# A change to a kernel

A Trainium2 kernel in raw Bass. Each change is traced through the code before it is run; then its result is given, and at the end why.

## The inputs

From the reference program:

~~~python
kernel_name = 'mk_flamingo_gated_d1_seqx_r8_f0e491'
~~~

The reference program's inputs, by name, type and shape:

~~~text
x: float32 [4, 256, 256]
ctx_512: float32 [4, 256, 64]
g_xattn: float32 [1]
g_ffn: float32 [1]
L0_xattn_q_norm_w: float32 [256]
L0_xattn_k_norm_w: float32 [64]
L0_xattn_w_out: float32 [256, 256]
L0_ffn_wq: float32 [256, 2048]
L0_ffn_bq: float32 [2048]
L0_ffn_wk: float32 [256, 2048]
L0_ffn_bk: float32 [2048]
L0_ffn_wv: float32 [256, 2048]
L0_ffn_bv: float32 [2048]
L0_ffn_wo: float32 [2048, 256]
L0_ffn_bo: float32 [256]
L0_ffn_ln1_w: float32 [256]
L0_ffn_ln1_b: float32 [256]
L0_ffn_ln2_w: float32 [256]
L0_ffn_ln2_b: float32 [256]
L0_ffn_w_gate: float32 [256, 4]
L0_ffn_we1: float32 [4, 256, 256]
L0_ffn_be1: float32 [4, 256]
L0_ffn_we2: float32 [4, 256, 256]
L0_ffn_be2: float32 [4, 256]
~~~

## The kernel

This version passes the check below. Parts that the changes do not touch are left out, as marked.

~~~python
from contextlib import ExitStack
import numpy as np
import concourse.bass as bass
from concourse import mybir
F32 = mybir.dt.float32
F32R = mybir.dt.float32r
BF16 = mybir.dt.bfloat16
I32 = mybir.dt.int32
U16 = mybir.dt.uint16
ALU = mybir.AluOpType
ACT = mybir.ActivationFunctionType
AX = mybir.AxisListType
P = 128
B, S, D = 4, 256, 256
NT = B * S // P
KT = D // P
# ... lines 17 to 21 left out
H, HD = 16, 128
NP = H // 2
U = 2 * B
NU = NP * U
LEAD = 6
E, I, IT = 4, 256, 2
NE = E * IT
WE_CUT = (KT * E * I + NE * D) // NP
# ... lines 30 to 32 left out
C_ID, C_MASK, C_XCOS, C_XSIN, C_RCOSQ, C_RSINQ, C_RCOSK, C_RSINK, C_TIE = 0, 128, 384, 416, 448, 704, 960, 1216, 1472
# ... lines 34 to 37 left out
def build_kernel(nc, x, ctx_in, cst, cols, rows, bv, wqkv, wo, w_out_t, w_gate, be2, we, out):
    with ExitStack() as stack:
# ... lines 40 to 45 left out
        x_sb = sb("x_sb", [P, NT, D])
# ... lines 47 to 54 left out
        w_out_sb = sb("w_out_sb", [P, KT, D])
        w_gate_sb = sb("w_gate_sb", [P, KT, 32])
        yacc = sb("yacc", [P, NT, D])
# ... lines 58 to 61 left out
        small = sb("small", [P, 160])
        stg = sb("stg", [P, 3, KT, 256])
        stgo = sb("stgo", [P, 2, D])
# ... lines 65 to 67 left out
        wvH = sb("wvH", [P, KT, 256], F32R)
        wvL = sb("wvL", [P, KT, 256], F32R)
        woH = sb("woH", [P, 2, D], F32R)
        woL = sb("woL", [P, 2, D], F32R)
# ... lines 72 to 89 left out
        oL = o_parts[:, 1, :].rearrange("p (m r n) -> p m r n", m=2, r=2)
        weH = sb("weH", [P, 4096], F32R)
        weL = sb("weL", [P, 4096], F32R)
        stge = sb("stge", [P, WE_CUT])
        we1H = weH[:, 0:2048].rearrange("p (k n) -> p k n", k=KT)
        we1L = weL[:, 0:2048].rearrange("p (k n) -> p k n", k=KT)
        we2H = weH[:, 2048:4096].rearrange("p (e n) -> p e n", e=NE)
        we2L = weL[:, 2048:4096].rearrange("p (e n) -> p e n", e=NE)
        G = sb("G", [P, 2, 512])
# ... lines 99 to 105 stand in the diff
        qpack = q_room[:, :].bitcast(BF16).rearrange("p (x t h s d) -> p x t h s d", x=2, t=2, h=8, s=XS)
        kT = yacc[:, :, :].rearrange("p t n -> p (t n)").bitcast(BF16).rearrange("p (b g n) -> p b g n", b=B, g=XG)
        qT = qk_room[:, :, :].rearrange("p a n -> p (a n)").bitcast(BF16).rearrange("p (x t h n) -> p x t h n", x=2, t=2, h=8)
        v_slots = room[:, 0:NT * XG * VP].rearrange("p (n d) -> p n d", d=VP)
        oT = V[:, 0:2, :]
        WC = sb("WC", [P, 2, 2, P])
        WS = sb("WS", [P, 2, 2, P])
        qf, qf2, qr = G[:, 0, 0:256], G[:, 0, 256:512], G[:, 1, 0:256]
        on = sb("on", [P, 2, D])
# ... lines 115 to 122 left out
        squares = nh[:, 0, 0:64]
        hT = sm[:, :, :].rearrange("p a n -> p (a n)")[:, 0:512].rearrange("p (k n) -> p k n", k=KT)
        bank = [ps(f"bank{n}") for n in range(8)]
        S_B = bank[0:2]
        PT_B = bank[2:4]
        O_B = bank[4:6]
        ident = cst_sb[:, C_ID:C_ID + P]
        ident_bf = bf_sb[:, 0:P]
        mask_bf = bf_sb[:, P:2 * P]
        names = """d_x0 d_x1 d_x2 d_x3 d_ctx d_cst d_ident d_rope d_cols d_rows d_bv d_wout d_small d_wqkv d_wo d_we d_sw0 d_sw1 d_sw2 d_sw3 d_out
        bf_ready dve_seq pool_seq ssk_done k_scale q_table wtab_ready va_ready qn_ready q_parts qpack_ready kpack_ready q_first_pe q_first q0_part q0_late q0_ready k0_part k0_ready
        m6_pe m7_pe m6_free m7_free s_pe s_max st_pe s_exp pv_pe oT_ready o_pe o_done tanh_done
# ... lines 135 to 141 stand in the diff
        x_v = x.rearrange("b (t p) d -> p (b t) d", p=P)
        ctx_v = ctx_in.rearrange("b (t p) d -> p (b t) d", p=P)
        out_v = out.rearrange("b (t p) d -> p (b t) d", p=P)
        def piece(k):
            g, j = divmod(k, 3)
            return (g, 0, [4 * g + n for n in range(4)]) if j == 0 else (g, 1, [4 * g + 2 * (j - 1) + n for n in range(2)])
        def prob_slot(m, z):
            return probs[:, 3 * (m % 2) + z, :]
        M6, M7 = [("Q", 0, 0, 0)], [("K", 0), ("K", 1), ("K", 2)]
# ... lines 151 to 175 left out
        def unrolled_steps(step):
            for T in range(NU + 6):
                step(*divmod(T, U))
        def unit(i, j, lag):
            if not isinstance(i, int):
                return True
            return 0 <= U * i + j - lag < NU
# ... lines 183 to 188 left out
        def value_bank(j):
            return bank[2 + j % 2]
        h2T = qk_room[:, :, :].rearrange("p a n -> p (a n)").rearrange("p (k n) -> p k n", k=KT)
        second_nh = (nh, on)
        def output_bank(m):
            return bank[5 if isinstance(m, int) and m == NU // 2 - 1 else 7]
        def first_bank(n):
            return bank[n]
        def out_bank(m, hf):
            return bank[(6, 2)[m % 2] + hf]
        bank_bf = [bank[n][:, :].bitcast(BF16) for n in (6, 7)]
# ... lines 200 to 202 left out
        def _(sp):
            for b in range(B):
                sp.dma_start(x_sb[:, 2 * b:2 * b + 2, :], x_v[:, 2 * b:2 * b + 2, :]).then_inc(s[f"d_x{b}"], 16)
                if b == 0:
                    sp.dma_start(cst_sb[:, C_MASK + P:C_RCOSQ], cst[:, C_MASK + P:C_RCOSQ]).then_inc(s["d_cst"], 16)
                    sp.dma_start(cst_sb[:, C_ID:C_ID + P], cst[:, C_ID:C_ID + P]).then_inc(s["d_ident"], 16)
                    sp.wait_ge(s["d_x0"], 16)
                    sp.wait_ge(s["d_rows"], 16)
            sp.wait_ge(s["d_ctx"], 32)
            sp.dma_start(cols_sb[:, :], cols).then_inc(s["d_cols"], 16)
            sp.dma_start(cst_sb[:, C_MASK:C_MASK + P], cst[:, C_MASK:C_MASK + P]).then_inc(s["d_rope"], 16)
            sp.dma_start(cst_sb[:, C_RCOSQ:C_END], cst[:, C_RCOSQ:C_END]).then_inc(s["d_rope"], 16)
            sp.dma_start(stg[:, :, :, :], wqkv[0]).then_inc(s["d_wqkv"], 16)
            sp.dma_start(stgo[:, :, :], wo[0]).then_inc(s["d_wo"], 16)
            sp.dma_start(w_out_sb[:, :, :], w_out_t).then_inc(s["d_wout"], 16)
            sp.dma_start(stge[:, :], we[0]).then_inc(s["d_we"], 16)
            sp.wait_ge(s["gate_zero"], 1)
            sp.dma_start(w_gate_sb[:, :, 0:E], w_gate).then_inc(s["d_small"], 16)
            sp.dma_start(bv_cols[:, :], bv.rearrange("o (h d) -> d (o h)", d=HD), allow_slow_non_contiguous=True).then_inc(s["d_bv"], 16)
            sp.wait_ge(s["wv_ready"], 1)
            sp.wait_ge(s["wqk_ready"], 4)
            sp.dma_start(stg[:, :, :, :], wqkv[1]).then_inc(s["d_wqkv"], 16)
            sp.wait_ge(s["wo_ready"], 1)
            sp.dma_start(stgo[:, :, :], wo[1]).then_inc(s["d_wo"], 16)
            def swap(n, q):
                sp.wait_ge(s["chunk_sin"], n + 1)
                sp.dma_start(qk_sw[q][0:64, :], qk_t[q][64:128, :]).then_inc(s[f"d_sw{q}"], 16)
                sp.dma_start(qk_sw[q][64:128, :], qk_t[q][0:64, :]).then_inc(s[f"d_sw{q}"], 16)
            for n in range(LEAD):
                swap(n, n % 4)
            def step(i, j):
                if unit(i, j, -LEAD):
                    swap(U * i + j + LEAD, (j + LEAD) % 4)
                if unit(i, j, 1):
                    sp.wait_ge(s["b_split"], U * i + j)
                    if unit(i, j, 5):
                        sp.wait_ge(s["b_merge"], U * i + j - 4)
                    sp.dma_start_transpose(turned[:, (j - 1) % 4, :, :], halves[:, 1 - j % 2, :, :].rearrange("p h n -> p (h n)")).then_inc(s[f"d_pt{1 - j % 2}"], 16)
# ... lines 241 to 249 stand in the diff
        def _(pool):
            seq = [0]
            def link(ins):
                seq[0] += 1
                ins.then_inc(s["pool_seq"], 1)
                pool.wait_ge(s["pool_seq"], seq[0])
            pool.memset(w_gate_sb[:, :, :], 0.0).then_inc(s["gate_zero"], 1)
            link(pool.memset(room[:, 0:NT * XG * VP], 0.0))
# ... lines 258 to 260 left out
            for t in range(2):
                def table(col, heads):
                    return cst_sb[:, col + t * XD:col + (t + 1) * XD].unsqueeze(1).to_broadcast([P, heads, XD])
# ... lines 264 to 269 left out
            def q_tables(X):
                for t in range(2):
                    c = cst_sb[:, C_XCOS + t * XD:C_XCOS + (t + 1) * XD].unsqueeze(1).to_broadcast([P, 8, XD])
                    sn = cst_sb[:, C_XSIN + t * XD:C_XSIN + (t + 1) * XD].unsqueeze(1).to_broadcast([P, 8, XD])
# ... lines 274 to 279 left out
            def prep(b, X):
# ... lines 281 to 285 left out
                elif b:
# ... lines 287 to 296 left out
                link(pool.tensor_tensor(qf[:, :], qf[:, :], qf2[:, :], ALU.add))
# ... lines 298 to 301 left out
                link(pool.tensor_tensor(r, f, part[:, :, 0, :], ALU.subtract))
                link(pool.tensor_copy(part[:, :, 3, :], r))
                link(pool.tensor_tensor(r, r, part[:, :, 3, :], ALU.subtract))
                pool.tensor_copy(part[:, :, 6, :], r).then_inc(s["q_parts"], 1)
                pool.wait_ge(s["q_parts"], 2 * b + X + 1)
            def keys(b):
# ... lines 308 to 315 left out
                link(pool.tensor_tensor(kf, kf, kf2, ALU.add))
                pool.wait_ge(s["k_scale"], 1 if b == 0 else 2)
                link(pool.tensor_tensor(both(kr), both(kf), small[:, k_scale(b):k_scale(b) + 2].unsqueeze(2).to_broadcast([P, 2, 64]), ALU.mult))
                part = kpack[:, 8 * b:8 * (b + 1), :, :]
                for m in range(3):
# ... lines 321 to 326 left out
                    if m < 2:
                        link(pool.tensor_tensor(heads(kr), heads(kr), part[:, :, m, :], ALU.subtract))
# ... lines 329 to 338 left out
            cut = slice(P, 2 * P)
# ... lines 340 to 345 left out
            link(pool.tensor_tensor(first_qf[:, cut], first_qf[:, cut], first_qf2[:, cut], ALU.add))
            part = qpack[:, 0, 1, :, :, :]
            for m in range(2):
                pool.tensor_copy(part[:, :, 3 * m, :], r if m else f).then_inc(s["q0_late"], 1)
                pool.wait_ge(s["q0_late"], m + 1)
                link(pool.tensor_tensor(r, r if m else f, part[:, :, 3 * m, :], ALU.subtract))
            pool.tensor_copy(part[:, :, 6, :], r).then_inc(s["q_parts"], 1)
            q_tables(1)
            def low_qk(c, p):
# ... lines 355 to 358 left out
                pool.tensor_tensor(wqkL[:, c], stg[:, k, :, r * HD:(r + 1) * HD], wqkH[:, c].bitcast(F32),
                                   ALU.subtract).then_inc(s["wqk_ready"], 1)
            def low_v(p):
                pool.wait_ge(s["wv_half"], p + 1)
                pool.tensor_tensor(wvL[:, :, :], stg[:, W_V, :, :], wvH[:, :, :].bitcast(F32), ALU.subtract).then_inc(s["wv_ready"], 1)
            def low_o(p):
                pool.wait_ge(s["wo_half"], p + 1)
                pool.tensor_tensor(woL[:, :, :], stgo[:, :, :], woH[:, :, :].bitcast(F32), ALU.subtract).then_inc(s["wo_ready"], 1)
# ... lines 367 to 383 left out
            for c in range(4):
                r, k = divmod(c, 2)
                pool.tensor_copy(wqkH[:, c], stg[:, k, :, r * HD:(r + 1) * HD]).then_inc(s["wqk_half"], 1)
                low_qk(c, 0)
            pool.tensor_copy(wvH[:, :, :], stg[:, W_V, :, :]).then_inc(s["wv_half"], 1)
# ... lines 389 to 392 left out
            def hidden_low(b):
# ... lines 394 to 397 left out
                cut = slice(256 * b, 256 * (b + 1))
                parts = slice(0, KT if b < B - 1 else 1)
                pool.tensor_tensor(hL[:, parts, cut], hT[:, parts, :], hH[:, parts, cut].bitcast(F32), ALU.subtract).then_inc(s["h_ready"], 1)
                y = yacc[:, 2 * b:2 * b + 2, :]
                if b < B - 1:
                    pool.wait_ge(s["res_ready"], b + 1)
                else:
                    for t in range(2):
                        n = 2 * b + t
                        pool.tensor_scalar(yacc[:, n, :], x_sb[:, n, :], mv[:, n, 0:1], small[:, 116 + t:117 + t], ALU.subtract, ALU.mult).then_inc(s["res_ready"], 1)
                    pool.wait_ge(s["res_ready"], B + 1)
                pool.tensor_tensor(y, y, rows_sb[:, R_BO:R_BO + D].unsqueeze(1).to_broadcast([P, 2, D]), ALU.add).then_inc(s["yacc_init"], 1)
            def rope_add(n, sw_count, q, c, g):
# ... lines 411 to 413 left out
                pool.tensor_tensor(v, v, qk_sw[q], ALU.subtract).then_inc(s["rope_done"], 1)
# ... lines 415 to 434 left out
            def step(i, j):
# ... lines 436 to 444 left out
                if more and j < 4:
                    if i:
                        low_qk(j, i + 1)
                    elif 1 <= j < 3:
# ... lines 449 to 455 left out
                if j == 7 and not (isinstance(i, int) and i >= NP):
                    pool.wait_ge(s["we_half"], i + 1)
                    cut = bass.ds(WE_CUT * i, WE_CUT)
                    pool.tensor_tensor(weL[:, cut], stge[:, :], weH[:, cut].bitcast(F32), ALU.subtract).then_inc(s["we_ready"], 1)
# ... lines 460 to 465 left out
            def hidden_low2(b):
                pool.wait_ge(s["c_hH"], b + 1)
                cut = slice(256 * b, 256 * (b + 1))
                pool.tensor_tensor(hL[:, :, cut], h2T[:, :, cut], hH[:, :, cut].bitcast(F32), ALU.subtract).then_inc(s["c_h"], 1)
            def middle_low(n):
                pool.wait_ge(s["c_gH"], n + 1)
                pool.tensor_tensor(GL[:, (n // 2) % 2, n % 2, :], G[:, n % 2, :], GH[:, (n // 2) % 2, n % 2, :].bitcast(F32),
                                   ALU.subtract).then_inc(s["c_gL"], 1)
            hidden_low2(0)
            hidden_low2(1)
            for n in range(2 * NE):
# ... lines 477 to 480 left out
        def _(act):
            act.dma_start(rows_sb[:, 0:R_BO], rows[:, 0:R_BO].to_broadcast([P, R_BO])).then_inc(s["d_rows"], 16)
# ... lines 483 to 485 left out
            def square(t):
                if t:
                    act.wait_ge(s["ssk_done"], t)
                act.activation(squares, ctx_sb[:, t, :], ACT.Square, accum_out=small[:, 8 + t:9 + t]).then_inc(s["ssk_done"], 1)
# ... lines 490 to 492 left out
            act.activation(ident_bf, ident, ACT.Copy).then_inc(s["bf_ready"], 1)
            act.wait_ge(s["d_cst"], 16)
            act.activation(mask_bf, cst_sb[:, C_MASK + P:C_MASK + 2 * P], ACT.Copy, scale=-1.0).then_inc(s["bf_ready"], 1)
# ... lines 496 to 499 left out
            act.dma_start(rows_sb[:, R_BO:R_END], rows[:, R_BO:R_END].to_broadcast([P, R_END - R_BO])).then_inc(s["d_rows"], 16)
# ... lines 501 to 506 left out
            def o_evac(b):
                act.wait_ge(s["m6_pe"], m6["OT", b] + 1)
                act.activation(onT[:, :, :, :].rearrange("p k t n -> p (k t n)"), bank[6][:, :], ACT.Copy).then_inc(s["m6_free"], 1)
            def hidden_t(b):
                act.wait_ge(s["m7_pe"], m7["NT", b] + 1)
                act.wait_ge(s["h_ready"], b)
                for k in range(KT):
                    ins = act.activation(hT[:, k, :], bank[7][:, 256 * k:256 * (k + 1)], ACT.Identity, bias=cols_sb[:, B_L1B + k:B_L1B + k + 1],
                                         scale=cols_sb[:, B_L1W + k:B_L1W + k + 1])
                    ins.then_inc(s["hT_done"], 1)
                act.wait_ge(s["hT_done"], KT)
                act.memzero(small[:, 110:111]).then_inc(s["m7_free"], 1)
# ... lines 519 to 522 left out
            def oT_evac(m):
# ... lines 524 to 526 left out
                act.activation(oT[:, m % 2, :], bank[4][:, 0:256], ACT.Copy).then_inc(s["oT_ready"], 1)
            def x_exp(p):
# ... lines 529 to 532 left out
                act.activation(prob_slot(m, z), PT_B[p % 2][:, :], ACT.Exp).then_inc(s["s_exp"], 1)
            def pack(b, X):
                act.wait_ge(s["q_parts"], 2 * b + X + 1)
                v = qpack[:, X, :, :, :, :].rearrange("p t h s d -> p (t h) s d")
                for m, (a, e) in enumerate(((1, 3), (4, 6), (7, 8))):
                    ins = act.activation(v[:, :, a:e, :], v[:, :, 3 * m:3 * m + 1, :].to_broadcast([P, 16, e - a, XD]), ACT.Copy)
                ins.then_inc(s["qpack_ready"], 1)
            def q_slots(X, t):
                t0, t1 = (0, 2) if t is None else (t, t + 1)
                v = qpack[:, X, t0:t1, :, :, :].rearrange("p t h s d -> p (t h) s d")
                for m, (a, e) in enumerate(((1, 3), (4, 6), (7, 8))):
                    if X == 0 and t == 0:
                        act.wait_ge(s["q0_part"], m + 1)
                    elif X == 0:
                        act.wait_ge(s["q0_late" if m < 2 else "q_parts"], (1, 2, 1)[m])
                    ins = act.activation(v[:, :, a:e, :], v[:, :, 3 * m:3 * m + 1, :].to_broadcast([P, 8 * (t1 - t0), e - a, XD]), ACT.Copy)
# ... lines 549 to 563 left out
            act.activation(small[:, 96:98], rows_sb[:, R_GX:R_GX + 2], ACT.Tanh).then_inc(s["tanh_done"], 1)
# ... lines 565 to 589 left out
            def last_h_high():
                cut = slice(256 * (B - 1), 256 * B)
# ... lines 592 to 595 left out
            def v_out(m, b):
                act.wait_ge(s["v_pe"], m + 1)
                act.activation(V[:, 2 * b:2 * b + 2, :].rearrange("p t n -> p (t n)"), bank[6][:, :], ACT.Copy).then_inc(s["v_ready"], 1)
            def high_qk(i, c):
# ... lines 600 to 603 left out
                act.activation(wqkH[:, c], stg[:, k, :, r * HD:(r + 1) * HD], ACT.Copy).then_inc(s["wqk_half"], 1)
            def high_v(i):
                act.wait_ge(s["v_pe"], 4 * i + 4)
                act.activation(wvH[:, :, :], stg[:, W_V, :, :], ACT.Copy).then_inc(s["wv_half"], 1)
# ... lines 608 to 615 left out
            def step(i, j):
# ... lines 617 to 625 left out
                if unit(i, j, 0):
# ... lines 627 to 629 left out
                    for t in range(2):
                        a, e = ((0, P), (P, 3 * P))[t]
                        ins = act.activation(PR[:, q, a:e], sm[:, q, a:e], ACT.Exp, bias=nm[:, q, t:t + 1], scale=-1.0,
# ... lines 633 to 644 left out
                if more and j < 4:
                    if i if isinstance(i, int) else True:
                        high_qk(i, j)
                    elif j < 2:
# ... lines 649 to 664 left out
                if j == 6 and not (isinstance(i, int) and i >= NP - 2):
                    act.wait_ge(s["wqk_ready"], 4 * (i + 2))
                    act.wait_ge(s["wv_ready"], i + 2)
                    act.dma_start(stg[:, :, :, :], wqkv[bass.ds(i + 2, 1)].rearrange("a p w k n -> (a p) w k n")).then_inc(s["d_wqkv"], 16)
            steps(act, step, 2)
            def hidden_high2(b):
                act.wait_ge(s["c_hT"], b + 1)
                act.activation(hH[:, :, 256 * b:256 * (b + 1)], h2T[:, :, 256 * b:256 * (b + 1)], ACT.Copy).then_inc(s["c_hH"], 1)
            hidden_high2(0)
            hidden_high2(1)
            act.wait_ge(s["b_wo"], NU // 2)
            for n in range(2 * NE):
                if n in (2, 4):
                    hidden_high2(1 + n // 2)
# ... lines 679 to 686 stand in the diff
                    act.wait_ge(s["c_gL"], n - 1)
                act.activation(G[:, n % 2, :], bank[n % 2][:, :], ACT.Gelu,
                               bias=cols_sb[:, B_BE1 + m:B_BE1 + m + 1]).then_inc(s["c_gelu"], 1)
                act.wait_ge(s["c_gelu"], n + 1)
                if n >= 4:
                    act.wait_ge(s["c_exp_pe"], 2 * (n // 2 - 1))
                act.activation(GH[:, (n // 2) % 2, n % 2, :], G[:, n % 2, :], ACT.Copy).then_inc(s["c_gH"], 1)
        @block.vector
        def _(dve):
            seq = [0]
            def link(ins):
                seq[0] += 1
                ins.then_inc(s["dve_seq"], 1)
                dve.wait_ge(s["dve_seq"], seq[0])
            def rsqrt_seed(v, y, h):
                dve.tensor_scalar(y.bitcast(I32), v.bitcast(I32), -0.5, RSQRT_SEED, ALU.mult, ALU.add)
                link(dve.tensor_scalar(h, v, -0.5, None, ALU.mult))
            def rsqrt_step(h, y, t, n):
# ... lines 705 to 711 left out
                link(dve.scalar_tensor_tensor(y, t, 1.5, y, ALU.add, ALU.mult))
            SM = lambda a, n: small[:, a:a + n]
            q_scale = lambda n: 32 + n if n < 2 else 52 + n
            def spread(first, last):
                for t in range(first, last):
                    if t % 2 == 0:
                        dve.wait_ge(s[f"d_x{t // 2}"], 16)
                    ins = dve.bn_stats(bnst[:, t, :], x_sb[:, t, :])
# ... lines 720 to 726 left out
            dve.tensor_scalar(SM(16, 2), mv[:, 0:2, 1], 1.0 + EPS, EPS * EPS, ALU.mult, ALU.add)
            dve.wait_ge(s["ssk_done"], 2)
            link(dve.tensor_scalar(SM(18, 2), SM(8, 2), XD / 64, XD * EPS, ALU.mult, ALU.add))
# ... lines 730 to 732 left out
            dve.memset(small[:, 110:111], 0.0).then_inc(s["k_scale"], 1)
            def norm_q(b):
                if b >= 2:
                    dve.wait_ge(s["q_parts"], 2 * (b - 1))
                for t in range(2):
                    n = 2 * b + t
                    ins = dve.tensor_scalar(qn[:, b % 2, t, :], x_sb[:, n, :], mv[:, n, 0:1], small[:, q_scale(n):q_scale(n) + 1], ALU.subtract, ALU.mult)
# ... lines 740 to 746 left out
            cut = slice(0, P)
# ... lines 748 to 753 left out
            link(dve.tensor_tensor(first_qf[:, cut], first_qf[:, cut], first_qf2[:, cut], ALU.add))
            part = qpack[:, 0, 0, :, :, :]
            for m in range(3):
                dve.tensor_copy(part[:, :, 3 * m, :], r if m else f).then_inc(s["q0_part"], 1)
                dve.wait_ge(s["q0_part"], m + 1)
                if m < 2:
                    link(dve.tensor_tensor(r, r if m else f, part[:, :, 3 * m, :], ALU.subtract))
# ... lines 761 to 764 left out
            dve.tensor_scalar(SM(48, 6), SM(10, 6), XD / 64, XD * EPS, ALU.mult, ALU.add)
            link(dve.tensor_scalar(SM(42, 6), mv[:, 2:NT, 1], 1.0 + EPS, EPS * EPS, ALU.mult, ALU.add))
            rsqrt_seed(SM(42, 12), SM(54, 12), SM(70, 12))
            def norm_out(m):
# ... lines 769 to 772 left out
                o = bank[5][:, 0:256].rearrange("p (t h d) -> p t h d", t=2, h=4)
                r = rden[:, m % 2, :, :]
                dve.reciprocal(r.unsqueeze(3), o[:, :, :, XD:XD + 1]).then_inc(s["o_done"], 1)
                dve.wait_ge(s["o_done"], 2 * m + 1)
                ins = dve.tensor_tensor(on[:, :, 64 * g:64 * (g + 1)].rearrange("p t (h d) -> p t h d", d=XD), o[:, :, :, 0:XD],
                                        r.unsqueeze(3).to_broadcast([P, 2, 4, XD]), ALU.mult)
                ins.then_inc(s["o_done"], 1)
            def residual(b, phase):
                v, y, h, w = SM(112, 4), SM(116, 4), SM(120, 4), SM(136, 4)
                xb = x_sb[:, 2 * b:2 * b + 2, :]
                if phase == 0:
                    dve.wait_ge(s["m7_pe"], m7["PJ", b] + 1)
                    dve.wait_ge(s["tanh_done"], 1)
                    ins = dve.scalar_tensor_tensor(xb.rearrange("p t n -> p (t n)"), bank[7][:, :], small[:, 96:97],
                                                   xb.rearrange("p t n -> p (t n)"), ALU.mult, ALU.add)
                    ins.then_inc(s["m7_free"], 1)
                if phase == 1:
                    dve.wait_ge(s["m7_free"], m7["PJ", b] + 1)
                    for t in range(2):
                        ins = dve.bn_stats(bnst[:, t, :], x_sb[:, 2 * b + t, :])
# ... lines 793 to 796 left out
                if phase == 2:
                    dve.tensor_scalar(v[:, 0:2], mv[:, 2 * b:2 * b + 2, 1], EPS, None, ALU.add)
                    link(dve.tensor_scalar(v[:, 2:4], mv[:, 2 * b:2 * b + 2, 1], 1.0 + EPS, EPS * EPS, ALU.mult, ALU.add))
# ... lines 800 to 802 left out
                if phase == 5:
                    if b:
                        dve.wait_ge(s["m7_pe"], m7["NT", b - 1] + 1)
                    for t in range(2):
                        n = 2 * b + t
                        ins = dve.tensor_scalar(nh[:, t, :], x_sb[:, n, :], mv[:, n, 0:1], y[:, 2 + t:3 + t], ALU.subtract, ALU.mult)
                    ins.then_inc(s["nh_ready"], 1)
                    if b < B - 1:
                        for t in range(2):
                            n = 2 * b + t
                            ins = dve.tensor_scalar(yacc[:, n, :], x_sb[:, n, :], mv[:, n, 0:1], y[:, t:t + 1], ALU.subtract, ALU.mult)
                        ins.then_inc(s["res_ready"], 1)
            def affine(b, dst, bank_n, w, bias):
                for k in range(KT):
                    ins = dve.tensor_scalar(dst[:, k, :], bank[bank_n][:, 256 * k:256 * (k + 1)], cols_sb[:, w + k:w + k + 1],
                                            cols_sb[:, bias + k:bias + k + 1], ALU.mult, ALU.add)
                return ins
            def hidden_t(b):
# ... lines 821 to 828 left out
                dve.memset(small[:, 110:111], 0.0).then_inc(s["hT_ready"], 1)
            def x_max(p):
# ... lines 831 to 837 left out
                dve.tensor_reduce(nxm[:, m % 3, a:a + len(heads)], S_B[p % 2][:, :].rearrange("p (h n) -> p h n", h=len(heads)),
                                  AX.X, ALU.max, negate=True).then_inc(s["s_max"], 1)
            for p in range(NPX + VLAG):
# ... lines 841 to 848 left out
                if p == 2:
                    dve.memset(small[:, 110:111], 0.0).then_inc(s["k_scale"], 1)
# ... lines 851 to 862 left out
            def rope_part(out, source, c, col):
                return dve.scalar_tensor_tensor(out.rearrange("p (b t) -> p b t", b=2), source[:, :].rearrange("p (b t) -> p b t", b=2),
                                                qk_bias[:, c:c + 1], cst_sb[:, col:col + 256].unsqueeze(1).to_broadcast([P, 2, 256]),
                                                ALU.add, ALU.mult)
# ... lines 867 to 873 left out
            groups = (slice(0, 512), slice(512, 1024))
# ... lines 875 to 886 left out
            for k in range(KT):
                dve.tensor_scalar(hT[:, k, :], bank[7][:, 256 * k:256 * (k + 1)], cols_sb[:, B_L1W + k:B_L1W + k + 1],
                                  cols_sb[:, B_L1B + k:B_L1B + k + 1], ALU.mult, ALU.add).then_inc(s["hT_half" if k == 0 else "m7_free"], 1)
            dve.wait_ge(s["hH_ready"], B)
            tail = slice(256 * (B - 1), 256 * B)
            dve.tensor_tensor(hL[:, 1, tail], hT[:, 1, :], hH[:, 1, tail].bitcast(F32), ALU.subtract).then_inc(s["hL_half"], 1)
            rope(2)
            rope(3)
            def second_norm(b, phase, batches=1):
                n = 2 * batches
                v, y, h, w = SM(112, n), SM(116, n), SM(120, n), SM(136, n)
                if phase == 0:
                    dve.wait_ge(s["b_yadd"], NU // 2 - B + b + batches)
                    for t in range(n):
                        ins = dve.bn_stats(bnst[:, t, :], yacc[:, 2 * b + t, :])
# ... lines 902 to 905 left out
                if phase == 1:
                    link(dve.tensor_scalar(v, mv[:, 2 * b:2 * b + n, 1], EPS, None, ALU.add))
# ... lines 908 to 910 left out
                if phase == 5:
                    for t in range(n):
                        if b + t // 2 >= 2 and t % 2 == 0:
                            dve.wait_ge(s["c_tr"], b + t // 2 - 1)
                        ins = dve.tensor_scalar(second_nh[(b + t // 2) % 2][:, t % 2, :], yacc[:, 2 * b + t, :], mv[:, 2 * b + t, 0:1],
                                                y[:, t:t + 1], ALU.subtract, ALU.mult)
                        if t % 2:
                            ins.then_inc(s["c_nh"], 1)
            def second_t(b):
                dve.wait_ge(s["c_tr"], b + 1)
                affine(b, h2T[:, :, 256 * b:256 * (b + 1)], 4, B_L2W, B_L2B).then_inc(s["c_hT"], 1)
            def o_low(i, j):
                dve.wait_ge(s["b_oH"], U * i + j - 3)
                h = oH[:, ((j - 4) // 2) % 2, j % 2, :]
                dve.scalar_tensor_tensor(oL[:, ((j - 4) // 2) % 2, j % 2, :], value_bank(j)[:, 0:256], head_bias(j), h.bitcast(F32),
                                         ALU.add, ALU.subtract).then_inc(s["b_oL"], 1)
            def maxima(i, j):
# ... lines 928 to 931 left out
                dve.memset(small[:, 111:112], 0.0)
                dve.tensor_tensor_reduce(sm[:, q, 0:P], S_B[q][:, 0:P], cst_sb[:, C_MASK + P:C_MASK + 256], 1.0, 3e38,
                                         ALU.add, ALU.min, nm[:, q, 0:1])
                dve.tensor_tensor_reduce(sm[:, q, P:3 * P], S_B[q][:, P:3 * P], cst_sb[:, C_MASK:C_MASK + 256], 1.0, 3e38,
                                         ALU.add, ALU.min, nm[:, q, 1:2]).then_inc(s["b_max"], 1)
# ... lines 937 to 945 left out
            def step(i, j):
# ... lines 947 to 962 left out
                if j % 2 == 1 and unit(i, j, 7):
# ... lines 964 to 966 left out
                    y = yacc[:, 2 * b:2 * b + 2, :].rearrange("p t n -> p (t n)")
                    dve.tensor_tensor(y, y, output_bank(B * i + m)[:, :], ALU.add).then_inc(s["b_yadd"], 1)
# ... lines 969 to 971 left out
                if unit(i, j, 0):
                    dve.wait_ge(s["b_exp"], 2 * (T + 1))
                    dve.reciprocal(rs[:, q, :], rs[:, q, :]).then_inc(s["b_recip"], 1)
# ... lines 975 to 978 left out
                    o_low(i, j)
                for b, phase in extra.get(T, []) if isinstance(i, int) and not last else []:
                    second_t(b) if phase < 0 else second_norm(b, phase)
            steps(dve, step)
            for phase in range(6):
                second_norm(2, phase, 2)
            second_t(2)
            second_t(3)
            Gt = lambda a, n: gate[:, a:a + n]
# ... lines 988 to 993 stand in the diff
            link(dve.tensor_reduce(Gt(96, 8), V3(0), AX.X, ALU.max))
            dve.tensor_tensor(V3(32), V3(0), Gt(96, 8).unsqueeze(2).to_broadcast([P, NT, E]), ALU.subtract).then_inc(s["c_gmax"], 1)
            dve.wait_ge(s["c_gexp"], 1)
            link(dve.tensor_reduce(Gt(104, 8), V3(64), AX.X, ALU.add))
            link(dve.reciprocal(Gt(112, 8), Gt(104, 8)))
            link(dve.tensor_tensor(V3(64), V3(64), Gt(112, 8).unsqueeze(2).to_broadcast([P, NT, E]), ALU.mult))
            Q4 = lambda a: gate[:, a:a + 128].rearrange("p (t e f) -> p t e f", e=E, f=E)
            for e in range(E):
                pe_ = V3(64)[:, :, e:e + 1].to_broadcast([P, NT, E])
                dve.tensor_tensor(Q4(120)[:, :, e, :], V3(64), pe_, ALU.is_gt)
                ins = dve.tensor_tensor(Q4(248)[:, :, e, :], V3(64), pe_, ALU.is_equal)
            link(ins)
            tie = cst_sb[:, C_TIE:C_TIE + 16].unsqueeze(1).to_broadcast([P, NT, 16])
            q16 = gate[:, 248:376].rearrange("p (t f) -> p t f", t=NT)
            link(dve.tensor_tensor(q16, q16, tie, ALU.mult))
            link(dve.tensor_tensor(Gt(120, 128), Gt(120, 128), Gt(248, 128), ALU.add))
            rank = gate[:, 408:440]
            link(dve.tensor_reduce(rank, gate[:, 120:248].rearrange("p (n f) -> p n f", f=E), AX.X, ALU.add))
            first, second = gate[:, 120:152], gate[:, 152:184]
            dve.tensor_scalar(first, rank, 0.0, None, ALU.is_equal)
            link(dve.tensor_scalar(second, rank, 1.0, None, ALU.is_equal))
            dve.tensor_tensor(Gt(184, 32), first, Gt(64, 32), ALU.mult)
            link(dve.tensor_tensor(Gt(216, 32), second, Gt(64, 32), ALU.mult))
            dve.tensor_reduce(Gt(376, 8), V3(184), AX.X, ALU.add)
# ... lines 1018 to 1056 stand in the diff
            pe.wait_ge(s["d_ident"], 16)
            def k_turn(b):
                if b == 0:
                    pe.wait_ge(s["k0_ready"], 3)
                else:
                    pe.wait_ge(s["kpack_ready"], b)
                if b:
                    pe.wait_ge(s["m7_free"], m7["K", b])
                for g in range(XG):
# ... lines 1066 to 1082 left out
            def out_turn(b):
# ... lines 1084 to 1086 left out
                for k in range(KT):
                    for t in range(2):
                        ins = pe.transpose(bank[6][:, (2 * k + t) * P:(2 * k + t + 1) * P], on[:, t, k * P:(k + 1) * P], ident)
                ins.then_inc(s["m6_pe"], 1)
            def out_project(b):
# ... lines 1092 to 1096 left out
                for t in range(2):
                    for k in range(KT):
                        ins = pe.matmul(bank[7][:, 256 * t:256 * (t + 1)], onT[:, k, t, :], w_out_sb[:, k, :], start=(k == 0), stop=(k == 1))
                ins.then_inc(s["m7_pe"], 1)
            def norm_turn(b):
# ... lines 1102 to 1104 left out
                for k in range(KT):
                    for t in range(2):
                        ins = pe.transpose(bank[7][:, (2 * k + t) * P:(2 * k + t + 1) * P], nh[:, t, k * P:(k + 1) * P], ident)
# ... lines 1108 to 1123 left out
            def x_turned(p):
# ... lines 1125 to 1130 left out
                if z == 0:
                    by_head = PT_B[p % 2][:, :].rearrange("p (h n) -> p h n", h=4)
                    pe.matmul(by_head, kT[:, b, g, 0:P], qT[:, h // 8, 0, h % 8:h % 8 + 4, :], start=True, stop=False)
                    pe.matmul(by_head, mask_bf, ident_bf.unsqueeze(1).to_broadcast([P, 4, P]), start=False, stop=False)
                    for n in range(4):
                        ins = pe.matmul(by_head[:, n, :], nxm[:, m % 3, n:n + 1].to_broadcast([P, P]), ident_bf, start=False, stop=(n == 3))
                else:
# ... lines 1138 to 1142 left out
                    pe.matmul(by_keys[:, 1, :, :], mask_bf, ident_bf.unsqueeze(1).to_broadcast([P, 2, P]), start=False, stop=False)
                    for n in range(2):
                        ins = pe.matmul(by_keys[:, :, n, :], nxm[:, m % 3, 4 + first + n:5 + first + n].to_broadcast([P, P]),
                                        ident_bf.unsqueeze(1).to_broadcast([P, 2, P]), start=False, stop=(n == 1))
                ins.then_inc(s["st_pe"], 1)
            def x_values(m):
# ... lines 1149 to 1154 left out
                for kt, t in ((0, 0), (0, 1), (1, 1)):
                    for n in range(4):
                        z, c = (0, n) if t == 0 else (1 + n // 2, 2 * kt + n % 2)
                        ins = pe.matmul(bank[4][32 * n:32 * (n + 1), t * P:(t + 1) * P], v_slots[:, XG * (2 * b + kt) + g, :],
                                        prob_slot(m, z)[:, c * P:(c + 1) * P], start=(kt == 0), stop=(kt == t))
                ins.then_inc(s["pv_pe"], 1)
            def o_turn(m):
# ... lines 1162 to 1164 left out
                for t in range(2):
                    ins = pe.transpose(bank[5][:, t * P:(t + 1) * P], oT[:, m % 2, t * P:(t + 1) * P], ident)
# ... lines 1167 to 1213 left out
            def project_qk(n, q, c, g, guard):
                if guard:
                    pe.wait_ge(s["chunk_cos"], n - 1)
                cut = slice(512 * g, 512 * (g + 1))
                three(O_B[q][:, :], [((wqkH[:, c, k, :], wqkL[:, c, k, :]), (hH[:, k, cut], hL[:, k, cut])) for k in range(KT)]).then_inc(s["chunk_pe"], 1)
            def project_v(m, b, guard):
                if guard:
                    pe.wait_ge(s["v_ready"], m)
                for t in range(2):
                    cut = slice((2 * b + t) * P, (2 * b + t + 1) * P)
                    ins = three(bank[6][:, 256 * t:256 * (t + 1)], [((hH[:, k, cut], hL[:, k, cut]), (wvH[:, k, :], wvL[:, k, :])) for k in range(KT)])
                ins.then_inc(s["v_pe"], 1)
            def scores(i, j):
# ... lines 1227 to 1231 left out
                first, second, both = (slice(256 * b + x, 256 * b + y) for x, y in ((0, P), (P, 2 * P), (0, 2 * P)))
# ... lines 1233 to 1258 left out
            def step(i, j):
                T = U * i + j
                q = j % 2
                early = isinstance(i, int) and (T == 0 or T > NU - LEAD)
                if unit(i, j, 0) and not early:
                    scores(i, j)
                if isinstance(i, int) and NU - LEAD <= T < NU - 1:
# ... lines 1266 to 1284 left out
                if j % 2 == 0 and unit(i, j, 6):
# ... lines 1286 to 1288 left out
                    if not (isinstance(i, int) and (i == 0 and mo == 0 or B * i + mo == NU // 2 - 1)):
                        pe.wait_ge(s["b_yadd"], 4 * i + mo)
# ... lines 1291 to 1294 left out
            def second_turn(b):
                pe.wait_ge(s["c_nh"], b + 1)
                if b:
                    pe.wait_ge(s["c_hT"], b)
                for k in range(KT):
                    for t in range(2):
                        ins = pe.transpose(bank[4][:, (2 * k + t) * P:(2 * k + t + 1) * P], second_nh[b % 2][:, t, k * P:(k + 1) * P], ident)
                ins.then_inc(s["c_tr"], 1)
# ... lines 1303 to 1307 left out
            def middle_part(n, first, size):
                c, m = divmod(n, NE)
                cut = slice(512 * c + first, 512 * c + first + size)
                return three(bank[n % 2][:, first:first + size],
                             [((we1H[:, k, m * P:(m + 1) * P], we1L[:, k, m * P:(m + 1) * P]), (hH[:, k, cut], hL[:, k, cut])) for k in range(KT)])
            def middle(n):
                if n >= 2:
                    pe.wait_ge(s["c_gelu"], n - 1)
                if n == NE:
                    pe.wait_ge(s["c_h"], B)
                middle_part(n, 0, 512).then_inc(s["c_mid"], 1)
            def expert_out(m):
                c, e = divmod(m, E)
                pe.wait_ge(s["c_gL"], 2 * m + 2)
                if m < 2:
                    pe.wait_ge(s["b_yadd"], NU // 2)
                for hf in range(2):
                    if m >= 2:
                        pe.wait_ge(s["c_acc"], 2 * (m - 2) + hf + 1)
                    for t in range(2):
                        cut = slice((2 * hf + t) * P, (2 * hf + t + 1) * P)
# ... lines 1329 to 1334 stand in the diff
                for n in range(2):
                    ins = middle_part(n, 256 * b, 256)
                    if b:
                        ins.then_inc(s["c_mid"], 1)
            second_turn(2)
            middle(2)
            second_turn(3)
            middle(3)
            pe.wait_ge(s["c_hT"], B)
            pe.wait_ge(s["d_small"], 16)
            pe.wait_ge(s["b_yadd"], NU // 2)
            for k in range(KT):
                for b in range(B):
                    ins = pe.matmul(bank[5][32 * b:32 * (b + 1), 0:256], w_gate_sb[:, k, :], h2T[:, k, 256 * b:256 * (b + 1)],
                                    start=(k == 0), stop=(k == 1))
            ins.then_inc(s["c_logit"], 1)
            expert_out(0)
            pe.wait_ge(s["c_lgT"], 1)
            for t in range(2):
                ins = pe.transpose(bank[4][:, t * P:(t + 1) * P], nh[:, 0, t * P:(t + 1) * P], ident)
            ins.then_inc(s["c_lg_pe"], 1)
# ... lines 1356 to 1364 stand in the diff
def constants():
    f = np.float32
    c = np.zeros((P, C_END), f)
    c[:, C_ID:C_ID + P] = np.eye(P, dtype=f)
    above = np.triu(np.ones((P, P), f), 1)
    c[:, C_MASK + P:C_MASK + 256] = above * f(BIG)
    def angles(width):
        inv = f(1.0) / f(10000.0) ** (np.arange(0, width, 2, dtype=f) / f(width))
        a = np.arange(S, dtype=f)[:, None] * inv[None, :].astype(f)
# ... lines 1374 to 1379 left out
    scale = f(-1.0 / np.sqrt(HD))
    cos_t, sin_t = np.concatenate([co, co], 1).T, np.concatenate([-si, si], 1).T
    c[:, C_RCOSQ:C_RCOSQ + 256] = cos_t * scale
    c[:, C_RSINQ:C_RSINQ + 256] = sin_t * scale
    c[:, C_RCOSK:C_RCOSK + 256] = cos_t
    c[:, C_RSINK:C_RSINK + 256] = sin_t
    c[:, C_TIE:C_TIE + 16] = np.tril(np.ones((E, E), f), -1).reshape(1, 16)
    return c
def kernel(**inputs):
# ... lines 1389 to 1399 left out
    arrays = {
# ... lines 1401 to 1408 left out
        "wo": w["wo"].reshape(NP, 2, P, D).swapaxes(1, 2),
        "w_out_t": kxn(a["L0_xattn_w_out"].T, KT),
        "w_gate": kxn(w["w_gate"], KT),
        "be2": w["be2"],
        "we": np.concatenate([kxn(w["we1"].transpose(1, 0, 2).reshape(D, E * I), KT).reshape(P, -1),
                              kxn(w["we2"].reshape(E * I, D), NE).reshape(P, -1)], 1).reshape(P, NP, WE_CUT).swapaxes(0, 1),
# ... lines 1415 to 1419 left out
    args.append(nc.dram_tensor("out_y", (B, S, D), F32, kind="ExternalOutput").ap())
# ... lines 1421 to 1423 left out
~~~

## The check

Each version is built for the chip and then run in the instruction-level simulator with its race detector on. The run must end, and the outputs must be finite and agree with the reference within bounds. A version can fail by a data race, a semaphore race, a deadlock, NaN or inf, wrong values, a read of memory that it has not written, or a refusal by the build. The simulator fills memory that was never written with NaN and refuses most reads of bytes that still belong to an earlier tile.

## Change 1, to the kernel above

~~~diff
--- before.py
+++ after.py
@@ -99,7 +99,8 @@
         GH = o_parts[:, :, :].rearrange("p m (k n) -> p m k n", k=IT)
         GL = qk_parts[:, :, :].rearrange("p m (k n) -> p m k n", k=IT)
         gate = sb("gate", [P, 512])
-        be2_rows = stg[:, 0:2, :, :].rearrange("p w k n -> p (w k n)").rearrange("p (e n) -> p e n", e=E)
+        be2_raw, be2_high, be2_low, be2_parts = stg[:, 0, 0, :], stg[:, 0, 1, :], stg[:, 1, 0, :], wvH[:, 0, :]
+        gates_turned = wvL[:, 0, :]
         nh = sb("nh", [P, 2, D])
         qn = sb("qn", [P, 2, 2, D])
         kpack = V[:, :, :].rearrange("p t n -> p (t n)").bitcast(BF16).rearrange("p (n s d) -> p n s d", s=XS, d=XD)
@@ -135,7 +136,7 @@
         nh_ready res_ready hT_half hT_done hH_half hL_half yacc_init hT_ready hH_ready h_ready we_half we_ready
         wqk_ready wqk_half wqk_bias wv_ready wv_half wo_ready wo_half b_recip c_gmax c_gexp c_gdiff chunk_pe chunk_sin chunk_cos rope_done bv_ready
         b_s b_max b_exp b_norm b_split d_pt0 d_pt1 b_merge b_pv b_oH b_oL b_wo b_yadd v_pe v_ready
-        c_nh c_tr c_hT c_hH c_h gate_zero d_be c_logit c_lgT c_lg_pe c_be c_mid c_gelu c_gH c_gL c_exp_pe c_acc c_fin"""
+        c_nh c_tr c_hT c_hH c_h gate_zero d_be c_logit c_lgT c_lg_pe c_half c_pack c_pack_pe c_gT c_be c_badd c_res c_mid c_gelu c_gH c_gL c_exp_pe c_acc"""
         s = {n: sem(n) for n in names.split()}
         def wait(eng, name, value):
             eng.wait_ge(s[name], value)
@@ -241,9 +242,12 @@
             unrolled_steps(step)
             sp.wait_ge(s["wqk_ready"], 4 * NP)
             sp.wait_ge(s["wv_ready"], NP)
-            sp.dma_start(be2_rows, be2.rearrange("(o e) n -> o e n", o=1).to_broadcast([P, E, D])).then_inc(s["d_be"], 16)
+            for q in range(4):
+                for r in range(3):
+                    row = 32 * q + E * r
+                    sp.dma_start(be2_raw[row:row + E, :], be2).then_inc(s["d_be"], 16)
             for b in range(B):
-                sp.wait_ge(s["c_fin"], b + 1)
+                sp.wait_ge(s["c_acc"], 2 * (E * (b // 2) + E - 1) + b % 2 + 1)
                 sp.dma_start(out_v[:, 2 * b:2 * b + 2, :], yacc[:, 2 * b:2 * b + 2, :]).then_inc(s["d_out"], 16)
             sp.wait_ge(s["d_out"], 16 * B)
         @block.gpsimd
@@ -679,8 +683,9 @@
                 if n == 4:
                     act.wait_ge(s["c_gmax"], 1)
                     act.activation(gate[:, 64:96], gate[:, 32:64], ACT.Exp).then_inc(s["c_gexp"], 1)
+                if n == 5:
                     act.wait_ge(s["c_gdiff"], 1)
-                    act.activation(gate[:, 400:408], gate[:, 392:400], ACT.Exp).then_inc(s["c_gexp"], 1)
+                    act.activation(gate[:, 400:408], gate[:, 392:400], ACT.Tanh, scale=-0.5).then_inc(s["c_gexp"], 1)
                 c, m = divmod(n, NE)
                 act.wait_ge(s["c_mid"], n + 1)
                 if n >= 2:
@@ -988,6 +993,25 @@
             V3 = lambda a: gate[:, a:a + 32].rearrange("p (t e) -> p t e", e=E)
             dve.wait_ge(s["c_logit"], 1)
             dve.tensor_copy(nh[:, 0, :], bank[5][:, 0:256]).then_inc(s["c_lgT"], 1)
+            dve.wait_ge(s["d_be"], 16 * 12)
+            is_low, is_high = small[:, 142:143], small[:, 143:144]
+            by_quad = ident.rearrange("p (q w) -> p q w", q=4)
+            half_g, minus_half_g = small[:, 140:141], small[:, 141:142]
+            dve.tensor_scalar(half_g, small[:, 97:98], 0.5, None, ALU.mult)
+            dve.tensor_scalar(minus_half_g, small[:, 97:98], -0.5, None, ALU.mult)
+            dve.tensor_reduce(is_high, by_quad[:, :, 0:2 * E], AX.XY, ALU.add)
+            dve.tensor_reduce(is_low, by_quad[:, :, 2 * E:3 * E], AX.XY, ALU.add)
+            link(dve.tensor_copy(be2_high.bitcast(F32R), be2_raw))
+            link(dve.tensor_tensor(be2_low, be2_raw, be2_high, ALU.subtract))
+            link(dve.tensor_scalar(be2_low, be2_low, is_low, None, ALU.mult))
+            dve.scalar_tensor_tensor(be2_parts, be2_high, is_high, be2_low, ALU.mult, ALU.add).then_inc(s["c_half"], 1)
+            def residual_form(b):
+                y = yacc[:, 2 * b:2 * b + 2, :].rearrange("p t n -> p (t n)")
+                xb = x_sb[:, 2 * b:2 * b + 2, :].rearrange("p t n -> p (t n)")
+                dve.scalar_tensor_tensor(y, y, small[:, 97:98], xb, ALU.mult, ALU.add).then_inc(s["c_res"], 1)
+            dve.wait_ge(s["b_yadd"], NU // 2)
+            residual_form(0)
+            residual_form(1)
             dve.wait_ge(s["c_lg_pe"], 1)
             link(dve.tensor_copy(Gt(0, 32).rearrange("p (b t e) -> p t b e", t=2, e=E),
                                  bank[4][:, 0:256].rearrange("p (t b w) -> p t b w", t=2, b=B)[:, :, :, 0:E]))
@@ -1018,39 +1042,52 @@
             link(dve.tensor_reduce(Gt(384, 8), V3(216), AX.X, ALU.add))
             dve.tensor_tensor(Gt(392, 8), Gt(384, 8), Gt(376, 8), ALU.subtract).then_inc(s["c_gdiff"], 1)
             dve.wait_ge(s["c_gexp"], 2)
-            link(dve.tensor_scalar(Gt(248, 8), Gt(400, 8), 1.0, None, ALU.add))
-            link(dve.reciprocal(Gt(256, 8), Gt(248, 8)))
-            link(dve.tensor_tensor(Gt(264, 8), Gt(256, 8), Gt(400, 8), ALU.mult))
+            dve.tensor_scalar(Gt(256, 8), Gt(400, 8), half_g, half_g, ALU.mult, ALU.add)
+            link(dve.tensor_scalar(Gt(264, 8), Gt(400, 8), minus_half_g, half_g, ALU.mult, ALU.add))
             dve.tensor_tensor(V3(120), V3(120), Gt(256, 8).unsqueeze(2).to_broadcast([P, NT, E]), ALU.mult)
             link(dve.tensor_tensor(V3(152), V3(152), Gt(264, 8).unsqueeze(2).to_broadcast([P, NT, E]), ALU.mult))
             link(dve.tensor_tensor(Gt(0, 32), Gt(120, 32), Gt(152, 32), ALU.add))
-            dve.wait_ge(s["d_be"], 16)
-            dve.wait_ge(s["b_yadd"], NU // 2)
-            for m in range(2 * E):
+            packed = nh[:, 1, :].rearrange("p (t b w) -> p b t w", t=2, w=32)
+            gates = gate[:, 0:32].rearrange("p (b t e) -> p b t e", b=B, e=E)
+            link(dve.tensor_copy(packed[:, :, :, 0:E].bitcast(F32R), gates))
+            dve.tensor_copy(packed[:, :, :, 2 * E:3 * E], packed[:, :, :, 0:E])
+            dve.tensor_tensor(packed[:, :, :, E:2 * E].bitcast(F32R), gates, packed[:, :, :, 0:E], ALU.subtract).then_inc(s["c_pack"], 1)
+            def accumulate(m):
                 c, e = divmod(m, E)
                 for hf in range(2):
                     b = 2 * c + hf
-                    if m:
+                    dve.wait_ge(s["c_exp_pe"], 2 * m + hf + 1)
+                    if e == 0:
+                        dve.wait_ge(s["c_res"], b + 1)
+                    elif e == 1:
+                        dve.wait_ge(s["c_badd"], b + 1)
+                    else:
                         dve.wait_ge(s["c_acc"], 2 * (m - 1) + hf + 1)
-                    for t in range(2):
-                        n = 2 * b + t
-                        ins = dve.scalar_tensor_tensor(yacc[:, n, :], be2_rows[:, e, :], gate[:, 4 * n + e:4 * n + e + 1], yacc[:, n, :],
-                                                       ALU.mult, ALU.add)
-                    ins.then_inc(s["c_be"], 1)
-                for hf in range(2):
-                    b = 2 * c + hf
-                    dve.wait_ge(s["c_exp_pe"], 2 * m + hf + 1)
-                    dve.wait_ge(s["c_be"], 2 * m + hf + 1)
                     for t in range(2):
                         n = 2 * b + t
                         ins = dve.scalar_tensor_tensor(yacc[:, n, :], out_bank(m, hf)[:, 256 * t:256 * (t + 1)],
                                                        gate[:, 4 * n + e:4 * n + e + 1], yacc[:, n, :], ALU.mult, ALU.add)
                     ins.then_inc(s["c_acc"], 1)
-                    if e == E - 1:
-                        dve.wait_ge(s["c_acc"], 2 * m + hf + 1)
-                        y = yacc[:, 2 * b:2 * b + 2, :].rearrange("p t n -> p (t n)")
-                        xb = x_sb[:, 2 * b:2 * b + 2, :].rearrange("p t n -> p (t n)")
-                        dve.scalar_tensor_tensor(y, y, small[:, 97:98], xb, ALU.mult, ALU.add).then_inc(s["c_fin"], 1)
+            def add_biases(c):
+                dve.wait_ge(s["c_be"], c + 1)
+                for hf in range(2):
+                    b = 2 * c + hf
+                    dve.wait_ge(s["c_acc"], 2 * E * c + hf + 1)
+                    y = yacc[:, 2 * b:2 * b + 2, :].rearrange("p t n -> p (t n)")
+                    dve.tensor_tensor(y, y, bank[4 + hf][:, :], ALU.add).then_inc(s["c_badd"], 1)
+            accumulate(0)
+            dve.wait_ge(s["c_pack_pe"], 1)
+            dve.tensor_copy(gates_turned, bank[4][:, 0:256]).then_inc(s["c_gT"], 1)
+            add_biases(0)
+            accumulate(1)
+            residual_form(2)
+            residual_form(3)
+            accumulate(2)
+            accumulate(3)
+            accumulate(4)
+            add_biases(1)
+            for m in range(5, 2 * E):
+                accumulate(m)
         @block.tensor
         def _(pe):
             pe.wait_ge(s["bf_ready"], 2)
@@ -1329,6 +1366,23 @@
                         ins = three(out_bank(m, hf)[:, 256 * t:256 * (t + 1)],
                                     [((GH[:, m % 2, k, cut], GL[:, m % 2, k, cut]), (we2H[:, 2 * e + k, :], we2L[:, 2 * e + k, :])) for k in range(IT)])
                     ins.then_inc(s["c_exp_pe"], 1)
+            def pack_turn():
+                pe.wait_ge(s["c_pack"], 1)
+                for t in range(2):
+                    ins = pe.transpose(bank[4][:, t * P:(t + 1) * P], nh[:, 1, t * P:(t + 1) * P], ident)
+                ins.then_inc(s["c_pack_pe"], 1)
+            def second_bias(c):
+                if c == 0:
+                    pe.wait_ge(s["c_gT"], 1)
+                    pe.wait_ge(s["c_half"], 1)
+                else:
+                    pe.wait_ge(s["c_badd"], 2)
+                for hf in range(2):
+                    rows_ = slice(32 * (2 * c + hf), 32 * (2 * c + hf) + 3 * E)
+                    for t in range(2):
+                        ins = pe.matmul(bank[4 + hf][:, 256 * t:256 * (t + 1)], gates_turned[rows_, t * P:(t + 1) * P], be2_parts[rows_, :],
+                                        start=True, stop=True)
+                ins.then_inc(s["c_be"], 1)
             pe.wait_ge(s["we_ready"], NP)
             for b in range(2):
                 pe.wait_ge(s["c_h"], b + 1)
@@ -1356,9 +1410,15 @@
             expert_out(1)
             middle(4)
             middle(5)
+            pack_turn()
             middle(6)
-            for n in range(7, 2 * NE):
+            middle(7)
+            second_bias(0)
+            expert_out(2)
+            for n in range(8, 2 * NE):
                 middle(n)
+                if n == 11:
+                    second_bias(1)
                 if n % 2:
                     expert_out((n - 3) // 2)
             expert_out(2 * E - 1)
~~~

### Trace

1. The diff, hunk by hunk.
   - Views: `be2_rows` goes. `be2_raw`, `be2_high`, `be2_low` become [P, 256] views of `stg`; `be2_parts` and `gates_turned` become views of `wvH` and `wvL` (F32R).
   - Semaphores: `c_fin` goes; `c_half c_pack c_pack_pe c_gT c_badd c_res` arrive.
   - SP: twelve 4-row DMAs into `be2_raw`; output waits move to `c_acc`.
   - ACT: the gate Exp becomes Tanh with scale -0.5, moved to n == 5.
   - DVE: bias split, `residual_form`, gates from tanh, packing into `nh[:, 1]`, `accumulate`, `add_biases`.
   - PE: `pack_turn`, and `second_bias` on banks 4 and 5, put in between the calls of `middle` and `expert_out`.

2. SP DMA rows. Row = 32q + 4r for r in 0..2, q in 0..3, so rows 32q to 32q+11 are written: 48 of 128 partitions. Total `d_be` is 12·16 = 192, and DVE waits 16·12 = 192, the full total, so partial counts of concurrent DMAs cannot meet it early. SP waits `wqk_ready` 4·NP and `wv_ready` NP first. `stg` readers are high_qk/low_qk and high_v/low_v; both low passes follow the high ones, so the buffer is free of them.

3. Rows 12 to 31 of each quadrant in `be2_raw`. Are they unwritten? `be2_raw = stg[:, 0, 0, :]` was filled on all 128 partitions by `sp.dma_start(stg[:, :, :, :], wqkv[0])` and later loads. They hold old weights: finite and initialised. `tensor_copy(be2_high, be2_raw)` reads all P rows legally. `be2_high = stg[:,0,1,:]` and `be2_low = stg[:,1,0,:]` are likewise initialised. For those rows is_low = is_high = 0, so parts are 0, and PE only reads rows 0..11 anyway.

4. Selectors. `by_quad = ident.rearrange("p (q w) -> p q w", q=4)`, summed over [:, :, 0:8] and XY: 1 for p%32 in 0..7. `is_low` sums 8:12: 1 for p%32 in 8..11. Output is [P,1], from a two-dim XY reduce. `ident` is awaited through `d_ident` by PE; DVE's own wait is not printed, but `c_logit` comes from PE after its `d_ident` wait, and DVE waits `c_logit`. Closed.

5. `small` columns 140..143. `second_norm` uses SM(112,4)...SM(136, n) with n up to 4: 136..139. SM(70,12) and 116/117 lie elsewhere. Width is 160. The columns do not clash with printed users. `half_g` reads `small[:, 97:98]`, the ACT Tanh under `tanh_done`; `residual` phase 0 waits `tanh_done` on DVE long before.

6. DVE same-engine order. `half_g`, `minus_half_g`, `is_high`, `is_low` carry no increment, followed by `link(tensor_copy)`. Does a later reader see them? `is_low` is read after two links; the passing code uses an unlinked instruction followed by a linked one (`dve.tensor_scalar(first...)` then `link(... second)`). A linked completion on a strict FIFO engine, as the Trainium skill describes VectorE's queue, comes after the earlier writes. `is_high` used in `be2_parts`: ordered by the same links. `link(tensor_scalar(be2_low, be2_low, is_low...))` precedes `be2_parts`. Closed.

7. `be2_parts = wvH[:, 0, :]`: who last reads wvH? PE `project_v` and Pool `low_v`. DVE waits `c_logit`, incremented by PE after all project_v matmuls in queue order; PE completes matmuls in program order per the skill. Pool's low_v is covered through `wv_ready` before `d_be`. `gates_turned` in wvL: written after `c_pack_pe`, later still. Types: both are F32R, so an F32R matmul pair. Rounded by write dtype: the F32R write of `be2_parts` rounds (high·1 + low·0 is exact; low part rounded at low magnitude). `gates_turned` is written from bank 4.

8. Value algebra. `packed` columns: 0:4 gate high, 8:12 gate high again, 4:8 gate low. `be2` rows: 0..7 high, 8..11 low. The product is gH·bH + gL·bH + gH·bL, the three-product form. Good. Does `packed` cover columns 12..31? `nh[:, 1, :]` holds old normalised values, finite, transposed to rows 12..31 and unused. The transpose against an identity puts each element in its own place, so these values do not leak.

9. Packing order. `nh[:, 1, :]` earlier readers: `norm_turn`, and `second_turn` b = 0, 2 (`second_nh[0] = nh`). `c_logit` comes after second_turn(3). ok. `link(tensor_copy(packed high))`, then the unlinked copy to 8:12 and the subtract with `c_pack`. PE's wait on `c_pack` is met by the subtract; the copy is earlier on the strict FIFO. Index: view "p (t b w) -> p b t w" with t=2, w=32 gives b=4; `gates` is p b t e, with n = 2b+t, matching 4·n+e. Transposing block t yields rows 32b + w, which `rows_` for batch 2c+hf selects. Correct.

10. Bias matmul: lhsT `gates_turned[rows_, t·P:(t+1)·P]` is [12, 128], rhs `be2_parts[rows_, :]` [12, 256]; start partitions 0, 32, 64, 96, K=12. Row tile positions 0 and 32 both in the c = 0 call, but `bank[4+hf]` differs per row tile: hf=0 at row tile 0 to bank 4, hf=1 at row tile 32 to bank 5. The skill's row-tile collision needs one bank; here each bank takes one row tile. For c=1: rows 64 to bank 4, 96 to bank 5. Two starts in one bank: t=1's `first_mm` clears bits, not data, and each group is a single matmul. Closed.

11. Bank 4 and 5 users: `second_bias(0)` waits `c_gT` 1: DVE has read bank 4 by then; bank 5 was read into `nh[:,0]` at `c_lgT`, awaited by PE before. `pack_turn` writes bank 4 after logits turned there; DVE reads those into Gt(0,32) linked, before `c_pack`. `second_bias(1)` waits `c_badd` 2, both adds done. `out_bank` is 6, 7, 2, 3; `middle` 0, 1. Disjoint.

12. Semaphore `c_acc`: accumulate increments m·2+hf+1; the order is 0..7 in sequence. Output waits: b=0: 2·3+1 = 7; b=1: 8; b=2: 15; b=3: 16. Correct. `expert_out` waits `c_acc` 2(m-2)+hf+1, consistent. e==0 waits `c_res` b+1: for c = 1, 3 and 4; residual_form(2),(3) precede accumulate(4). `add_biases(1)` waits `c_acc` 8+hf+1, fine. e==1 waits `c_badd` 3 or 4. e==2 waits `c_acc` 2(m-1)+hf+1. All met.

13. Deadlock walk. ACT n=4 needs `c_gmax`, which needs `c_lg_pe`; n=5 needs `c_gdiff`, then gexp 2. PE: expert_out(0), lg turn, expert_out(1), middle(4) waits `c_gelu` 3, middle(5) waits 4, then `pack_turn` waits `c_pack`, needing `c_gexp` 2, issued at ACT n=5 before its `c_mid` 6 wait. ACT n=4 first waits `c_mid` 5 and `c_exp_pe` 2·(1)=2: issued. n=5 same. Then middle 6, 7 wait gelu 5, 6: ok. ACT n=6: `c_exp_pe` 4, from expert_out(1). `second_bias(0)` waits `c_gT`, DVE after accumulate(0), which waits `c_exp_pe` 1, 2: issued. expert_out(2) waits `c_gL` 6 and `c_acc` 1, 2: ok. Loop n=8: gelu 7; ACT n=6,7 free. n=9: expert_out(3) waits `c_acc` 3, 4: accumulate(1) waits `c_badd` from `c_be` 1. n=11: middle(11) waits gelu 10; ACT n=8,9 need `c_exp_pe` 6; ok. `second_bias(1)` waits `c_badd` 2: done. expert_out(4) follows; add_biases(1) after accumulate(4). No cycle.

14. Gate values. tanh(-0.5·d), d = second−first: sigmoid(first−second) = 0.5 + 0.5·tanh(-d/2). Gt(256) = half_g·(1+t), the first's weight times g; Gt(264) = half_g·(1−t). Then y = g·yacc + xb with gates times g. The bias also carries g. Matches the old final form.

15. Remaining question: F32R operands. `tensor_copy(gates_turned, bank[4])` writes F32R, and transposed values are high/low parts written through `.bitcast(F32R)`; `packed` copy 8:12 is a copy of rounded values. The fp32 transpose against `ident` is exact as elsewhere. `gates_turned` rows 12..31 hold finite junk. `residual_form` reads yacc after `b_yadd` NU/2 and after second_norm's reads on the same engine; Pool's and PE's `yacc` use is earlier.

16. Weighing. The riskiest access is reuse of `wvH`/`wvL` and banks 4 and 5; `c_logit`, `c_gT` and `c_badd` close them. The XY reduce and the 12-row F32R matmul remain the slight build doubts. The forecast is a pass.

Verdict before the run: it passes the check (chance of passing: 80 in 100).

### Result

The version passed the check. It also gave the right result on a Trainium2 chip.

## Why change 1 passed

A near version failed with a data race:

~~~text
PsumBankConflict: PSUM bank conflict (core 0): PE WRITE(bank4) and the earlier PE WRITE(bank4) both use PSUM bank 4, partitions 0-31, and nothing orders them: the earlier instruction is PE instruction #2489 and engine PE is only synchronized with PE instructions through #2476. PSUM collision: two Tensor Engine matmuls from different row tiles (stationary operands at SBUF partitions 0 and 32, tiling mode 32x128) write the same PSUM bank quadrant (partitions 0-127 and 0-127) without ordering. The PE array runs different row tiles of one tiling mode concurrently; on trn2 this is NRT error 1004 (PSUM_COLLISION) at 4 or more fp32 columns per matmul and silently wrong sums at 1-2 columns.
[cut]
~~~

From that version to this one:

~~~diff
--- before.py
+++ after.py
@@ -1048,8 +1048,9 @@
             link(dve.tensor_tensor(V3(152), V3(152), Gt(264, 8).unsqueeze(2).to_broadcast([P, NT, E]), ALU.mult))
             link(dve.tensor_tensor(Gt(0, 32), Gt(120, 32), Gt(152, 32), ALU.add))
-            packed = nh[:, 1, :].rearrange("p (n w) -> p n w", w=32)
-            link(dve.tensor_copy(packed[:, :, 0:E].bitcast(F32R), V3(0)))
-            dve.tensor_copy(packed[:, :, 2 * E:3 * E], packed[:, :, 0:E])
-            dve.tensor_tensor(packed[:, :, E:2 * E].bitcast(F32R), V3(0), packed[:, :, 0:E], ALU.subtract).then_inc(s["c_pack"], 1)
+            packed = nh[:, 1, :].rearrange("p (t b w) -> p b t w", t=2, w=32)
+            gates = gate[:, 0:32].rearrange("p (b t e) -> p b t e", b=B, e=E)
+            link(dve.tensor_copy(packed[:, :, :, 0:E].bitcast(F32R), gates))
+            dve.tensor_copy(packed[:, :, :, 2 * E:3 * E], packed[:, :, :, 0:E])
+            dve.tensor_tensor(packed[:, :, :, E:2 * E].bitcast(F32R), gates, packed[:, :, :, 0:E], ALU.subtract).then_inc(s["c_pack"], 1)
             def accumulate(m):
                 c, e = divmod(m, E)
@@ -1377,8 +1378,9 @@
                 else:
                     pe.wait_ge(s["c_badd"], 2)
-                for n in range(4):
-                    rows_ = slice(32 * n, 32 * n + 3 * E)
-                    ins = pe.matmul(bank[4 + n // 2][:, 256 * (n % 2):256 * (n % 2 + 1)], gates_turned[rows_, c * P:(c + 1) * P], be2_parts[rows_, :],
-                                    start=True, stop=True)
+                for hf in range(2):
+                    rows_ = slice(32 * (2 * c + hf), 32 * (2 * c + hf) + 3 * E)
+                    for t in range(2):
+                        ins = pe.matmul(bank[4 + hf][:, 256 * t:256 * (t + 1)], gates_turned[rows_, t * P:(t + 1) * P], be2_parts[rows_, :],
+                                        start=True, stop=True)
                 ins.then_inc(s["c_be"], 1)
             pe.wait_ge(s["we_ready"], NP)
~~~

The place most easily broken is the bias matmul into banks 4 and 5. Each stationary slice has 3·E = 12 rows starting at partition 0, 32, 64 or 96, so every batch uses its own row tile. The deciding rule is on the Trainium skill's PSUM page, and the message repeats it: different row tiles may not write one PSUM bank at the same time, and software must keep them apart.

Here `bank[4 + hf]` and `rows_` both follow `hf`. In `second_bias(0)`, bank 4 receives only row tile 0 and bank 5 only 32; in `second_bias(1)` they receive 64 and 96. Between the calls, `pe.wait_ge(s["c_badd"], 2)` needs both DVE adds, which follow `c_be`. The two writes per bank, t = 0 and 1, share one row tile.

The near version looped `for n in range(4)` with `bank[4 + n // 2]`, so n = 0 and n = 1 sent row tiles 0 and 32 to bank 4 with no wait between. That matches the message's bank, tile starts and lack of ordering. The pair is likely the first call's, since the message gives ids rather than lines. Reordering `packed` to "p (t b w) -> p b t w" puts a batch's two tiles t in the same 32 rows, which allows one row tile per bank.

The trace in hindsight. The forecast was right. Step 10 decided it: "here each bank takes one row tile" recounts as 0 and 32 for c = 0, 64 and 96 for c = 1. Step 11 closes the change of tile between calls through `c_badd` 2, and step 9 has the layout that makes it possible. Step 5 rests partly on left-out users of `small`, and step 15's "exact as elsewhere" was a guess. The passing check settles the build doubts of step 16, the XY reduce and the 12-row F32R matmul. The chip's right result is a separate confirmation for that run.

To carry over. When a change adds matmuls whose stationary slices start at different 32-partition rows, list row tile against PSUM bank for every trip, and look for a wait wherever two row tiles meet in one bank.
